# A change to a kernel

A Trainium2 kernel in raw Bass. Each change is traced through the code before it is run; then its result is given, and at the end why.

## The inputs

From the reference program:

~~~python
kernel_name = 'mk_decoder_preln_d4_seqx_r4_38baa7'
~~~

The reference program's inputs, by name, type and shape:

~~~text
x: float32 [16, 128, 256]
ctx_768: float32 [16, 128, 192]
L0_attn_Wq: float32 [256, 256]
L0_attn_bq: float32 [256]
L0_attn_Wk: float32 [256, 256]
L0_attn_bk: float32 [256]
L0_attn_Wv: float32 [256, 256]
L0_attn_bv: float32 [256]
L0_attn_Wo: float32 [256, 256]
L0_attn_bo: float32 [256]
L0_xattn_Wq: float32 [256, 256]
L0_xattn_bq: float32 [256]
L0_xattn_Wk: float32 [192, 256]
L0_xattn_bk: float32 [256]
L0_xattn_Wv: float32 [192, 256]
L0_xattn_bv: float32 [256]
L0_xattn_Wo: float32 [256, 256]
L0_xattn_bo: float32 [256]
L0_xattn_ln_gamma: float32 [256]
L0_xattn_ln_beta: float32 [256]
L0_ffn_Wr: float32 [256, 32]
L0_ffn_br: float32 [32]
L0_ffn_Wg_s: float32 [256, 128]
L0_ffn_bg_s: float32 [128]
L0_ffn_Wu_s: float32 [256, 128]
L0_ffn_bu_s: float32 [128]
L0_ffn_Wd_s: float32 [128, 256]
L0_ffn_bd_s: float32 [256]
L0_ffn_Wg: float32 [32, 256, 128]
L0_ffn_bg: float32 [32, 128]
L0_ffn_Wu: float32 [32, 256, 128]
L0_ffn_bu: float32 [32, 128]
L0_ffn_Wd: float32 [32, 128, 256]
L0_ffn_bd: float32 [32, 256]
L1_attn_W_q: float32 [256, 256]
L1_attn_W_k: float32 [256, 256]
L1_attn_W_v: float32 [256, 256]
L1_attn_W_o: float32 [256, 256]
L1_attn_centers: float32 [16, 64, 16]
L1_attn_log_scales: float32 [16, 64]
L1_attn_amplitudes: float32 [16, 64]
L1_xattn_Wq: float32 [256, 1024]
L1_xattn_Wk: float32 [192, 1024]
L1_xattn_Wv: float32 [192, 1024]
L1_xattn_Wo: float32 [1024, 256]
L1_xattn_bo: float32 [256]
L1_ffn_w_gate: float32 [1024, 256]
L1_ffn_w_up: float32 [1024, 256]
L1_ffn_w_down: float32 [256, 1024]
L2_attn_norm_w: float32 [256]
L2_attn_out_w_blk: float32 [256, 512]
L2_attn_out_b_blk: float32 [256]
L2_attn_f_in_w: float32 [1288, 256]
L2_attn_f_conv_w: float32 [768, 4]
L2_attn_f_conv_b: float32 [768]
L2_attn_f_dt_bias: float32 [8]
L2_attn_f_A_log: float32 [8]
L2_attn_f_D: float32 [8]
L2_attn_f_gnorm_w: float32 [512]
L2_attn_f_out_w: float32 [256, 512]
L2_attn_b_in_w: float32 [1288, 256]
L2_attn_b_conv_w: float32 [768, 4]
L2_attn_b_conv_b: float32 [768]
L2_attn_b_dt_bias: float32 [8]
L2_attn_b_A_log: float32 [8]
L2_attn_b_D: float32 [8]
L2_attn_b_gnorm_w: float32 [512]
L2_attn_b_out_w: float32 [256, 512]
L2_xattn_Wq: float32 [256, 512]
L2_xattn_Wk: float32 [192, 512]
L2_xattn_Wv: float32 [192, 512]
L2_xattn_Wout: float32 [512, 256]
L2_xattn_bout: float32 [256]
L2_ffn_Wg: float32 [256, 8]
L2_ffn_W1: float32 [8, 256, 512]
L2_ffn_W2: float32 [8, 512, 256]
L3_attn_proj_w: float32 [256, 256]
L3_attn_proj_b: float32 [256]
L3_attn_wq: float32 [16, 16, 16]
L3_attn_wk: float32 [16, 16, 16]
L3_xattn_Wq: float32 [256, 512]
L3_xattn_Wk: float32 [192, 512]
L3_xattn_Wv: float32 [192, 512]
L3_xattn_Wo: float32 [512, 256]
L3_xattn_bo: float32 [256]
L3_ffn_W_fc: float32 [1024, 256]
L3_ffn_b_fc: float32 [1024]
L3_ffn_A_fc: float32 [16, 256]
L3_ffn_B_fc: float32 [1024, 16]
L3_ffn_W_proj: float32 [256, 1024]
L3_ffn_b_proj: float32 [256]
L3_ffn_A_proj: float32 [16, 1024]
L3_ffn_B_proj: float32 [256, 16]
~~~

## The kernel

This version passes the check below. Parts that the changes do not touch are left out, as marked.

~~~python
from contextlib import ExitStack, contextmanager
import itertools
from itertools import count
import numpy as np
import concourse.bass as bass
from concourse import mybir
F32 = mybir.dt.float32
BF16 = mybir.dt.bfloat16
F32R = mybir.dt.float32r
I32 = mybir.dt.int32
ALU = mybir.AluOpType
ACT = mybir.ActivationFunctionType
AX = mybir.AxisListType
P = 128
BATCH, SEQ, DIM = 16, 128, 256
KD = DIM // P
# ... lines 17 to 19 left out
GT = GROUP * SEQ
TOKENS = BATCH * SEQ
# ... lines 22 to 32 left out
        self.side, self.coming, self.issued, self.mine = "left", [], [0, 0], 1
# ... lines 34 to 93 left out
        self.engine, self.sem, self.count = engine, sem, 0
# ... lines 95 to 98 left out
def load_part(pairs):
    part = Part("load", "loaded")
    @part.sync
    def _(sp, s):
        for dst, src in pairs:
            sp.dma_start(dst, src).then_inc(s["loaded"], 16)
        sp.wait_ge(s["loaded"], 16 * len(pairs))
        yield
    return part
def fetch_next(k, sp):
    for dst, src in k.coming:
        sp.dma_start(dst, src).then_inc(k.loaded[1 - k.mine], 16)
    k.issued[1 - k.mine] += len(k.coming)
    k.coming = []
def landed(k, engine):
    if k.due:
        engine.wait_ge(k.loaded[k.mine], 16 * k.due)
def landed_next(k, engine):
    engine.wait_ge(k.loaded[1 - k.mine], 16 * k.issued[1 - k.mine])
def land_part(k, late=()):
    part = Part("land", "late")
    @part.sync
    def _(sp, s):
        for dst, src in late:
            sp.dma_start(dst, src).then_inc(s["late"], 16)
# ... lines 124 to 131 left out
def gemm_part(k, title, jobs, banks=range(8)):
    nc = k.nc
    B = len(banks)
    place, counts = [], {"act": 0, "dve": 0}
    for _, _, _, engine, _ in jobs:
        place.append((engine, counts[engine]))
        counts[engine] += 1
    part = Part(title, "product_ready act_took dve_took")
# ... lines 140 to 173 left out
def keep_warm(k, bank, count):
    ones = k.ones[:, :].bitcast(BF16)
# ... lines 176 to 203 left out
def feature_jobs(dst, weights, source, rows, width, bias=None, n0=0):
# ... lines 205 to 235 left out
def norm_part(k, g, dst, banks=(0, 1), all_tokens=None):
    nc = k.nc
    part = Part("norm", "step measured rooted normed turned")
# ... lines 239 to 276 left out
def norm_phase(k, g, dst, all_tokens=None):
    side_by_side(k, (norm_part(k, g, dst, all_tokens=all_tokens), 1))
def sb(k, stack, name, shape, dtype=F32):
    k.names += 1
    return stack.enter_context(k.nc.sbuf_tensor(f"{name}_{k.names}", shape, dtype, side=k.side))
# ... lines 282 to 284 left out
    k.side = {"left": "right", "right": "left"}[mine]
    yield
    k.side = mine
# ... lines 288 to 306 left out
def l0_attn(k):
# ... lines 308 to 310 left out
    with ExitStack() as stack:
# ... lines 312 to 318 left out
        side = sb(k, stack, "side", [P, 2])
# ... lines 320 to 371 left out
        order, taken_by, banks = {}, [], []
# ... lines 373 to 388 left out
        with phase(k, "attention", names) as (block, s_):
# ... lines 390 to 487 left out
            def _(dve):
# ... lines 489 to 502 left out
                def take_value(job):
                    _, g, j = job
                    dve.wait_ge(s_["made"], order[job] + 1)
# ... lines 506 to 522 left out
                def normalise(g):
                    dve.wait_ge(s_["rooted"], g)
                    if g >= 2:
                        dve.wait_ge(s_["made"], order["x", g - 1, 1] + 1)
# ... lines 527 to 560 left out
            def _(act):
# ... lines 562 to 575 left out
                def take_job(job):
                    kind, g, i = job
                    act.wait_ge(s_["made"], order[job] + 1)
# ... lines 579 to 588 left out
                    else:
                        if g >= 2:
                            act.wait_ge(s_["made"], order["v", g - 2, GROUP - 1] + 1)
# ... lines 592 to 631 left out
def cross_attention(k, layer, heads, wo_name, bo_name, kept=None, ternary_ahead=False):
# ... lines 633 to 638 left out
    with ExitStack() as stack:
# ... lines 640 to 667 left out
        def place(n):
# ... lines 669 to 686 left out
        order = {("keys", 0, 0): 0, ("keys", 0, 1): 1} if kept is None else {}
# ... lines 688 to 694 left out
        with phase(k, "cross", names) as (block, s_):
            @block.sync
            def _(sp):
                if kept is not None:
                    sp.dma_start(kT[0][:, :, :], kept.keys[0]).then_inc(s_["keys_in0"], 16)
# ... lines 700 to 702 left out
                if kept is not None:
                    for half in range(1, HALVES):
                        if half >= 2:
                            sp.wait_ge(s_["scored"], GROUP * (half - 1))
                        sp.dma_start(kT[half % 2][:, :, :], kept.keys[half]).then_inc(s_[f"keys_in{half % 2}"], 16)
# ... lines 708 to 711 left out
            def _(pe):
                done = {"double": 0, "project": 0, "xturn": 0}
                def double_took(job):
                    kind, half, _ = job
                    if kept is None:
                        pe.wait_ge(s_["first_took"], order[job] + 1)
                        pe.wait_ge(s_["second_took"], order[job] + 1)
# ... lines 719 to 853 left out
            def _(dve):
# ... lines 855 to 868 left out
                def take_second(kind, half, i):
                    dve.wait_ge(s_["double_made"], order[kind, half, i] + 1)
# ... lines 871 to 881 left out
                def ternary_step(s):
                    ahead = k.ahead
                    if s in SIZED:
                        i = SIZED.index(s)
                        landed_next(k, dve)
                        v_.tensor_reduce(ahead.size[:, i, 0:1], ahead.flat[i], AX.X, ALU.add, apply_absolute_value=True).then_inc(s_["sized"], 1)
# ... lines 888 to 934 left out
            def _(act):
# ... lines 936 to 942 left out
                def take_first(kind, half, i):
                    act.wait_ge(s_["double_made"], order[kind, half, i] + 1)
# ... lines 945 to 1017 left out
class Kept:
    JOBS = [(kind, g, i) for g in range(GROUPS) for kind in ("keys", "values") for i in range(2)]
    PIECES = 3 * len(JOBS)
    def __init__(self, k, stack, layer, ring):
        nc = k.nc
        self.k, self.layer, self.RING = k, layer, ring
        self.keys, self.values = (nc.dram_tensor(f"{layer}_{m}", (GROUPS, P, 4 * 512), F32, kind="Internal").ap().rearrange(
# ... lines 1025 to 1040 left out
        job, part = divmod(number, 3)
# ... lines 1042 to 1063 left out
    def store(self, sp, job, staging):
        kind, g, i = self.JOBS[job]
        sp.wait_ge(self.took, job + 1)
        dst = (self.keys if kind == "keys" else self.values)[g][:, 2 * i:2 * i + 2, :]
        sp.dma_start(dst, staging[:, job % self.RING, :, :]).then_inc(self.stored[job % self.RING], 16)
# ... lines 1069 to 1074 left out
        self.flat = [w[:, :, :].rearrange("p a b -> p (a b)") for w in sources]
# ... lines 1076 to 1080 left out
def l0_xattn(k):
# ... lines 1082 to 1085 left out
    with ExitStack() as stack:
# ... lines 1087 to 1092 left out
        side = sb(k, stack, "side", [P, 2])
# ... lines 1094 to 1123 left out
        def jobs_of(s):
            g, jj = group_of(s), step_of(s)
            first, second, late = (), (), []
            if in_group(g):
                if jj < 2:
                    first, second = ("qk", g, 2 * jj), ("qk", g, 2 * jj + 1)
                elif jj == 2:
                    first, second = ("v", g, 0), ("v", g, 1)
                else:
                    first, second = ("k", g, 0), ("k", g, 1)
# ... lines 1134 to 1136 left out
            return first, second, late
# ... lines 1138 to 1143 left out
        order, taken_by, banks = {}, [], []
        for s_ in slots:
            first_, second_, late_ = jobs_of(s_)
            for job in (first_, second_, *late_):
                if job:
                    banks.append((6, 0, 1, 2, 3, 4, 5)[len(order) % 7] if s_ <= -2 else 6)
                    order[job] = len(order)
                    engine = reader[job[0]]
                    taken_by.append((engine, 1 + sum(1 for e_, _ in taken_by if e_ == engine)))
        def job_bank(job):
            return k.ps[:, banks[order[job]], :]
        def job_before(at):
            return max((n for n in range(at) if banks[n] == banks[at]), default=None)
        names = ("loaded step scored peaked exped summed scaled turned copied mixed taken projected yed made act_took dve_took "
                 "squared rooted inverted normed united k_united resided pool_step outer_normed outered cleared expert")
        with phase(k, "attention", names) as (block, s_):
            def job_took(engine, job):
                by, at = taken_by[order[job]]
# ... lines 1162 to 1168 left out
            def _(pe):
# ... lines 1170 to 1187 left out
                def make(job):
                    kind, g, i = job
                    at = order[job]
# ... lines 1191 to 1242 left out
                for s in slots:
                    first, second, late = jobs_of(s)
                    coming, here, done = 0 <= s + 1 < BATCH, 0 <= s < BATCH, 0 <= s - 1 < BATCH
                    turning = bool(first) and first[0] == "k"
# ... lines 1247 to 1251 left out
                    if turning:
                        make(first)
                    if coming:
                        score(s + 1, 1)
                    if first and not turning:
                        make(first)
# ... lines 1258 to 1262 left out
                    if second:
                        make(second)
# ... lines 1265 to 1274 left out
            def _(dve):
# ... lines 1276 to 1288 left out
                def take_job(job):
                    kind, g, i = job
                    dve.wait_ge(s_["made"], order[job] + 1)
                    if order[job] == order["qk", 0, 0]:
# ... lines 1293 to 1351 left out
                def unite_keys(g, which):
                    if g >= 1:
                        dve.wait_ge(s_["made"], order["k", g - 1, 1] + 1)
                    for j in which:
                        v_.tensor_scalar(unit[:, j, 1, :], qk[:, j, 1, :], inverse[:, 2 * j + 1:2 * j + 2], None, ALU.mult).then_inc(s_["k_united"], 1)
                def normalise(g):
                    if g >= 1:
                        dve.wait_ge(s_["made"], order["x", g - 1, 1] + 1)
# ... lines 1360 to 1384 left out
                for s in slots:
                    first, second, late = jobs_of(s)
# ... lines 1387 to 1402 left out
                    if first and reader[first[0]] == "dve":
                        take_job(first)
# ... lines 1405 to 1411 left out
                    if jj == 2 and s >= 0:
                        invert(s)
                        if in_group(group_of(s)):
                            unite_keys(group_of(s), (0, 1))
                            take_job(second)
# ... lines 1417 to 1424 left out
                    if second and reader[second[0]] == "dve" and not (jj == 2 and s >= 0):
                        take_job(second)
# ... lines 1427 to 1431 left out
            def _(act):
# ... lines 1433 to 1446 left out
                def take_job(job):
                    kind, g, i = job
                    act.wait_ge(s_["made"], order[job] + 1)
# ... lines 1450 to 1454 left out
                    else:
                        if g >= 2:
                            act.wait_ge(s_["made"], order["qk", g - 2, GROUP - 1] + 1)
                        last = nc.scalar.activation(xT[g % 2][:, i, :], job_bank(job), ACT.Copy)
                    last.then_inc(s_["act_took"], 1)
                for s in slots:
                    first, second, late = jobs_of(s)
                    coming, here = 0 <= s + 1 < BATCH, 0 <= s < BATCH
                    turning = (first, second) if first and first[0] == "k" else ()
                    if first == ("k", 0, 0):
# ... lines 1465 to 1489 left out
            def _(pool):
                g_ = nc.gpsimd
                link = Link(pool, s_["pool_step"])
                def unite(s, g):
                    pool.wait_ge(s_["inverted"], round_of(s) + 1)
                    if g >= 1:
                        pool.wait_ge(s_["made"], order["q", g - 1, 1] + 1)
# ... lines 1497 to 1523 left out
                for kept, source in zip(k.last_y[1:], (gamma, beta)):
# ... lines 1525 to 1539 left out
def l0_ffn(k):
    nc = k.nc
    E, TOP, INNER = 32, 8, 128
# ... lines 1543 to 1555 left out
    with ExitStack() as stack:
# ... lines 1557 to 1560 left out
        before = sb(k, stack, "before", [P, P])
# ... lines 1562 to 1564 left out
        first = a + b + [(before[:, :], k.w["before"]), (inner[0][:, :], k.w["inner4"]), (inner[1][:, :], k.w["inner8"]),
# ... lines 1566 to 1574 left out
        yield first
# ... lines 1576 to 1586 left out
        place = sb(k, stack, "place", [P, GROUP * TOP])
# ... lines 1588 to 1610 left out
        JOBS = (("x", 0, 0), ("x", 0, 1), ("route", 0), ("rank", 0), ("shift", 0), ("own", 0), ("choose", 0),
# ... lines 1612 to 1615 left out
        LATE_AT = dict(zip(LATE, (1, 2, 4, 16, 24, 32, 38)))
# ... lines 1617 to 1649 left out
        with phase(k, "experts", names) as (block, s), ExitStack() as more:
            for r in range(4):
                s[f"wrote{r}"] = more.enter_context(nc.semaphore(f"experts_wrote{r}"))
# ... lines 1653 to 1658 left out
            def _(sp):
# ... lines 1660 to 1665 left out
                for m in range(ALL + 7):
# ... lines 1667 to 1673 left out
                    if m >= 7:
# ... lines 1675 to 1677 left out
                        sp.dma_start(back_dram[g][sl(j - BEGIN[g]), :], tile_out[:, j % 4, :]).then_inc(s[f"wrote{j % 4}"], 16)
                for r in range(4):
                    sp.wait_ge(s[f"wrote{r}"], 16 * len(range(r, ALL, 4)))
            @block.gpsimd
            def _(pool):
# ... lines 1683 to 1700 left out
                for g in range(2):
                    for r in range(4):
                        pool.wait_ge(s[f"wrote{r}"], 16 * len(range(r, BEGIN[g] + TILES[g], 4)))
# ... lines 1704 to 1711 left out
            def _(pe):
                expert_of = {}
                def make(job):
# ... lines 1715 to 1724 left out
                    elif kind == "route":
                        if i == 0:
                            landed(k, pe)
                        for j in range(SIZES[i]):
# ... lines 1729 to 1732 left out
                            nc.tensor.matmul(out, k.ones[0:1, :], br[0:1, :], start=True, stop=False)
                            for kt in range(KD):
                                last = nc.tensor.matmul(out, xT[chunk][:, kt, sl(j % GROUP)], wr[:, kt, :], start=False, stop=kt == KD - 1)
                    elif kind == "rank":
# ... lines 1737 to 1739 left out
                        last = nc.tensor.matmul(bank[:, 256:256 + width], k.ones[:, :], mine[:, 0:width], start=True, stop=True)
# ... lines 1741 to 1744 left out
                    elif kind == "own":
                        last = nc.tensor.matmul(bank[0:1, 256:256 + TILES[i]], k.ones[0:E, 0:1], behind[0:E, 0:TILES[i]], start=True, stop=True)
# ... lines 1747 to 1755 left out
                def turn(m):
# ... lines 1757 to 1759 left out
                    if m % BATCHED == 0:
# ... lines 1761 to 1763 left out
                        _, values = nc.values_load_multi_w_load_instructions(
                            owner[0:1, m:m + count], engines=[mybir.EngineType.PE], min_val=0, max_val=E - 1,
                            skip_runtime_bounds_check_because="the owners are clamped to the last expert")
                        expert_of.update({m + j: value for j, value in enumerate(values)})
# ... lines 1768 to 1862 left out
            def _(dve):
# ... lines 1864 to 1923 left out
                def rank(g):
# ... lines 1925 to 1935 left out
                    link(v.tensor_tensor_scan(ends[:, 0, :], k.ones[:, 0:E], spare[:, :], 0.0, ALU.mult, ALU.add))
# ... lines 1937 to 1946 left out
                    for half, chunk in enumerate(CHUNKS[g]):
# ... lines 1948 to 1953 left out
                        link(v.tensor_reduce(place[:, :], is_it[:, :, :], AX.X, ALU.add))
                        v.tensor_copy(index_of(sl(chunk, GROUP)).rearrange("p t c -> p (t c)"), place[:, :]).then_inc(s["indexed"], 1)
# ... lines 1956 to 1966 left out
                def take(u):
                    dve.wait_ge(s["downed"], u + 1)
                    if is_tile(u):
                        if u >= 4:
                            dve.wait_ge(s[f"wrote{u % 4}"], 16 * (u // 4))
# ... lines 1972 to 2018 left out
def l2_ffn(k):
    nc = k.nc
    n = "L2_ffn_"
    E, INNER, TOP = 8, 512, TOKENS // 8
# ... lines 2023 to 2028 left out
    k.expert_back, k.tiles_back = back_dram, TILES
    with ExitStack() as stack:
# ... lines 2031 to 2033 left out
        same, earlier, before, inner, order = (sb(k, stack, m, [P, P]) for m in ("same", "earlier", "before", "inner", "order"))
        starts = sb(k, stack, "starts", [P, TILES, E])
        constants = [(bits, "bits"), (same, "same"), (earlier, "earlier"), (before, "before"), (inner, "inner"), (order, "order")]
        kept = k.kept["L3_xattn"]
        first = a + kept.tables(stack) + [(dst[:], k.w[m]) for dst, m in constants] + [(starts[:, :, :], k.w["starts"])]
        yield first + [(experts[:, e, :], k.w[n + "experts"][e]) for e in range(E)]
# ... lines 2040 to 2050 left out
        place = sb(k, stack, "place", [P, BATCH])
# ... lines 2052 to 2089 left out
        with phase(k, "route", names) as (block, s), ExitStack() as more:
# ... lines 2091 to 2093 left out
            def _(sp):
# ... lines 2095 to 2097 left out
                for i in range(TILES + 4):
# ... lines 2099 to 2104 left out
                    if i >= 4:
                        j = i - 4
                        sp.wait_ge(s["taken"], j + 1)
                        sp.dma_start(back_dram[sl(j), :], tile_out[:, j % 4, :]).then_inc(k.wrote[j % 4], 16)
# ... lines 2109 to 2117 left out
            def _(pe):
# ... lines 2119 to 2156 left out
                nc.tensor.matmul(total_bank, k.ones[:, :], mine[:, :], start=True, stop=True).then_inc(s["ranked"], 1)
# ... lines 2158 to 2160 left out
                _, expert_of = nc.values_load_multi_w_load_instructions(
                    owner_now[0:1, :], engines=[mybir.EngineType.PE], min_val=0, max_val=E - 1,
                    skip_runtime_bounds_check_because="the owners are clamped to the last expert")
# ... lines 2164 to 2228 left out
            def _(dve):
# ... lines 2230 to 2263 left out
                v.tensor_tensor_scan(places[:, :], k.ones[:, :], tied[:, :], 0.0, ALU.mult, ALU.add).then_inc(s["settled"], 1)
# ... lines 2265 to 2273 left out
                link(v.tensor_tensor(chosen[:, :], chosen[:, :], order[:, :], ALU.mult))
# ... lines 2275 to 2284 left out
                link(v.tensor_tensor_scan(ends[:, :], k.ones[:, 0:E], spare[:, 0, :], 0.0, ALU.mult, ALU.add))
# ... lines 2286 to 2290 left out
                link(v.tensor_reduce(place[:, :], by_token(slots), AX.X, ALU.add))
                v.tensor_copy(index[:, :], place[:, :]).then_inc(s["indexed"], 1)
# ... lines 2293 to 2302 left out
                def take(i):
                    dve.wait_ge(s["downed"], i + 1)
                    if i >= 4:
                        dve.wait_ge(k.wrote[i % 4], 16 * (i // 4))
# ... lines 2307 to 2319 left out
def l3_ffn(k):
# ... lines 2321 to 2329 left out
    with ExitStack() as stack:
# ... lines 2331 to 2359 left out
        with phase(k, "feed", names) as (block, s):
# ... lines 2361 to 2369 left out
            def _(pe):
# ... lines 2371 to 2373 left out
                def spread(which):
                    pe.wait_ge(s["maxed"], which + 1)
                    nc.tensor.matmul(k.ps[:, 5, 0:1], k.ones[0:1, 0:P], row_[:, which, 1:2], start=True, stop=True).then_inc(s["spread"], 1)
# ... lines 2377 to 2417 left out
                def down(at):
# ... lines 2419 to 2427 left out
                    for half in range(KD):
# ... lines 2429 to 2431 left out
                        for i, (w, moving) in enumerate(passes):
# ... lines 2433 to 2634 left out
def l1_attn(k):
    nc = k.nc
    H, D, C = 16, 16, 64
    PAIRS, T, R = H // 2, 2, 4
    VW, PW = D + 1, 2 * D
    n = "L1_attn_"
    yield []
    with ExitStack() as stack:
# ... lines 2643 to 2650 left out
        shift_parts, ones = sb(k, stack, "shift_parts", [P, PAIRS, P], BF16), sb(k, stack, "ones", [P, P], BF16)
# ... lines 2652 to 2658 left out
        TOP, LAST = 8, BATCH - GROUP
# ... lines 2660 to 2665 left out
        def slot_work(g):
            here, there = 0 <= g < GROUPS, 0 <= g + 1 < GROUPS
            work = []
            for i, kind in enumerate(("k", "k", "q", "q")):
# ... lines 2670 to 2688 left out
        JOBS = [w for g in SLOTS for w in slot_work(g) if w[0] != "round"]
# ... lines 2690 to 2699 left out
        with phase(k, "affinity", names) as (block, s):
# ... lines 2701 to 2708 left out
            def _(sp):
                for pairs, name in ((a, "wq_in"), (b, "wk_in"), (tables, "tables"), (c, "wv_in"), (d, "wo_in")):
                    for dst, src in pairs:
                        sp.dma_start(dst, src).then_inc(s[name], 16)
# ... lines 2713 to 2715 left out
            def _(pe):
                def sum_squares():
                    pe.wait_ge(s["squared_centers"], 1)
                    for t in range(T):
                        for r in range(R):
                            rows = sl(r, PAD)
                            nc.tensor.matmul(lengths[:, r, t:t + 1], squares[rows, t, :], k.ones[rows, 0:1], start=True, stop=True)
                            last = nc.tensor.matmul(key_lengths[:, r, t, :], k.ones[rows, :], squares[rows, t, :], start=True, stop=True)
                    last.then_inc(s["summed"], 1)
                def measure(work):
# ... lines 2726 to 2730 left out
                    if kind == "k":
                        for r in range(R):
                            every = shift_parts[:, R * t + r, :].unsqueeze(1).broadcast_to([P, GROUP, P])
                            nc.tensor.matmul(k.ps[:, r, :], ones[:, :], every, start=True, stop=False)
# ... lines 2735 to 2865 left out
            def _(dve):
                v = nc.vector
                link = Link(dve, s["step"])
                def prepare():
                    measure(1)
                    link(v.memset(ones[:, :], 0.0))
                    dve.wait_ge(s["tables"], 16 * len(tables))
                    v.tensor_tensor(squares, centers[:, :, :], centers[:, :, :], ALU.mult).then_inc(s["squared_centers"], 1)
                    for row in (0, 64, 96):
                        last = v.memset(ones[row:row + 1, :], 1.0)
# ... lines 2876 to 2928 left out
                def take(job):
# ... lines 2930 to 2932 left out
                    if kind == "v":
                        last = v.tensor_copy(values[g % 2][:, i, 0:H * VW].rearrange("p (h d) -> p h d", d=VW)[:, :, 0:D],
                                             source[:, 0:DIM].rearrange("p (h d) -> p h d", d=D))
                    elif kind == "project":
                        last = v.tensor_tensor(row(g, i), source[:, 0:DIM], row(g, i), ALU.add)
                    elif kind == "turn":
                        for side in range(2):
                            rows = sl(side, C)
                            found = source[rows, 0:2 * P].rearrange("p (a d) -> p a d", d=PAD)
                            by = amplitude[rows, :].unsqueeze(2).broadcast_to([C, PAIRS, D])
                            v.tensor_tensor(pooled[rows, i, :, sl(side, D)], found[:, :, 0:D], by, ALU.mult)
                            last = v.tensor_tensor(sums[rows, i, :, sl(side, D)], found[:, :, D:VW].broadcast_to([C, PAIRS, D]), by, ALU.mult)
# ... lines 2945 to 3019 left out
def l1_ffn(k):
# ... lines 3021 to 3028 left out
    with ExitStack() as stack:
# ... lines 3030 to 3047 left out
        flat = [w[:, :, :].rearrange("p a b -> p (a b)") for w in (wg, wu, wd)]
# ... lines 3049 to 3067 left out
        JOBS = [job for slot in range(-1, GROUPS + 1) for job in jobs_of(slot)]
# ... lines 3069 to 3077 left out
        with phase(k, "ternary", names) as (block, s):
# ... lines 3079 to 3084 left out
            def _(sp):
                for dst, src in c:
                    sp.dma_start(dst, src).then_inc(s["late_down"], 16)
                for dst, src in kept_tables:
                    sp.dma_start(dst, src).then_inc(s["late_context"], 16)
# ... lines 3090 to 3094 left out
            def _(pe):
                def context(slot):
                    if slot == 0:
                        pe.wait_ge(s["late_context"], 16 * len(kept_tables))
                    for job in kept_in(slot):
                        if job == 4 * slot:
                            first = JOBS.index(jobs_of(slot)[0])
                            for earlier in JOBS[max(0, first - 2):first]:
# ... lines 3103 to 3107 left out
                def make(job):
# ... lines 3109 to 3123 left out
                    elif job[0] == "spread":
                        pe.wait_ge(s["summed_down"], 1)
                        last = nc.tensor.matmul(out[:, 0:1], k.ones[:, :], size[:, 2, 0:1], start=True, stop=True)
# ... lines 3127 to 3148 left out
                def unit(g, m):
# ... lines 3150 to 3157 left out
                    for i, (out, sem) in enumerate(((gate_bank(u), s["gated"]), (up_bank(u), s["upped"]))):
# ... lines 3159 to 3173 left out
            def _(act):
# ... lines 3175 to 3177 left out
                def add_up(i, landed_, summed):
                    act.wait_ge(landed_, 16)
                    nc.scalar.activation(junk, flat[i], ACT.Abs, accum_out=size[:, i, 0:1]).then_inc(summed, 1)
# ... lines 3181 to 3212 left out
            def _(dve):
# ... lines 3214 to 3217 left out
                def make_ternary(i, spread):
                    link(v.tensor_scalar(size[:, i, 1:2], spread, 1.0 / (DIM * INNER), 1e-5, ALU.mult, ALU.max))
                    link(v.reciprocal(size[:, i, 2:3], size[:, i, 1:2]))
                    link(v.tensor_scalar(flat[i], flat[i], size[:, i, 2:3], MAGIC, ALU.mult, ALU.add))
                    link(v.tensor_scalar(flat[i], flat[i], MAGIC, 1.0, ALU.subtract, ALU.min))
                    v.tensor_scalar(ternary[i][:, :], flat[i], -1.0, None, ALU.max).then_inc(s["ternary"], 1)
# ... lines 3224 to 3309 left out
def l2_attn(k):
# ... lines 3311 to 3314 left out
    JOBS = CH + M
# ... lines 3316 to 3321 left out
    with ExitStack() as stack:
# ... lines 3323 to 3325 left out
        for d in ways:
            for name, shape in (("conv_w", [P, CH, TAPS]), ("conv_b", [P, CH]), ("D", [P, M]), ("mask", [P, P])):
# ... lines 3328 to 3336 left out
        with ExitStack() as inner:
# ... lines 3338 to 3394 left out
            def _(pool, s):
                landed(k, pool)
                nc.gpsimd.tensor_copy(ident[:, :], k.ident[:, :])
                for number, d in enumerate(ways):
# ... lines 3399 to 3405 left out
            def to_scaled(dst, scale):
                return lambda nc, engine, bank: nc.vector.tensor_scalar(dst, bank, scale, None, ALU.mult)
# ... lines 3408 to 3435 left out
        with phase(k, "scan", names) as (block, s):
# ... lines 3437 to 3441 left out
            def _(pe):
# ... lines 3443 to 3458 left out
                def sum_decays(g):
                    need(pe, "decayed", g + 1)
                    for number, d in enumerate(ways):
# ... lines 3462 to 3470 left out
                def enter(u, i):
# ... lines 3472 to 3487 left out
                    for number, (w, x, kt) in enumerate(passes):
# ... lines 3489 to 3542 left out
                def square_sums(u):
                    need(pe, "squared", SQUARINGS * (u + 1))
                    need(pe, "meant", u - 1)
                    for j in range(GROUP):
                        last = nc.tensor.matmul(k.ps[:, 7, 128 + GROUP * (u % 2) + j:129 + GROUP * (u % 2) + j], squares[:, 0, sl(j)],
                                                k.ones[:, 0:1], start=True, stop=True)
# ... lines 3549 to 3707 left out
            def _(dve):
# ... lines 3709 to 3801 left out
                def skip(u, m):
                    dve.wait_ge(s["mixed"], M * u + m + 1)
                    v.scalar_tensor_tensor(y[u % 2][:, m, :], conved[u % 2][:, m, :], small[way(u), "D"][:, m:m + 1],
# ... lines 3805 to 3843 left out
def l3_attn(k):
    nc = k.nc
    H, D = 16, 16
    QT = TOKENS // P
    PAIRS, TILE = H // 2, P // 2
    Q_PARTS, K_PARTS, PLACES = (0, 0, 1), (0, 1, 0), (0, D, 2 * D + 2)
    DEEP = 3 * D + 2
    VW = D + 1
    CHUNK = 512
    CHUNKS = TOKENS // CHUNK
    n = "L3_attn_"
    parts_dram = nc.dram_tensor("parts", (4 * DIM, TOKENS), F32, kind="Internal").ap()
    zero_rows = nc.dram_tensor("zero_rows", (2 * TOKENS // DIM, DIM), F32, kind="Internal").ap()
    with ExitStack() as stack:
# ... lines 3858 to 3865 left out
        queries = [sb(k, stack, f"queries{i}", [P, TOKENS], F32R) for i in range(2)]
        keys = [sb(k, stack, f"keys{i}", [P, TOKENS], F32R) for i in range(2)]
        xT = [k.xT, *(sb(k, stack, f"xT{i}", [P, KD, GT]) for i in range(1, GROUPS))]
        with ExitStack() as inner:
            flat = [sb(k, inner, f"flat{i}", [P, KD, GT]) for i in range(2)]
            parts = [sb(k, inner, f"parts{i}", [P, 2, 2 * KD, GT], F32R) for i in range(2)]
            expert_rows = sb(k, inner, "expert_rows", [P, BATCH, DIM])
            names = ("step measured rooted normed xturned x_act x_dve flat_made flat_took qk_made "
                     "first second stored0 stored1 lined zeroed_rows combined")
            with phase(k, "split", names) as (block, s):
                @block.sync
                def _(sp):
                    for r in range(4):
                        sp.wait_ge(k.wrote[r], 16 * len(range(r, k.tiles_back, 4)))
                    fetch_next(k, sp)
                    sp.dma_start(zero_rows[:, :], k.zeros[0:2 * TOKENS // DIM, :]).then_inc(s["zeroed_rows"], 16)
                    for g in range(GROUPS):
                        for part, ready in enumerate((s["first"], s["second"])):
                            for i in range(2 * KD):
                                sp.wait_ge(ready, 2 * KD * g + i + 1)
                                row0 = ((i // KD) * 2 + part) * DIM + (i % KD) * P
                                sp.dma_start(parts_dram[row0:row0 + P, sl(g, GT)],
                                             parts[g % 2][:, part, i, :].bitcast(F32)).then_inc(s[f"stored{g % 2}"], 16)
# ... lines 3889 to 3894 left out
                def _(pe):
# ... lines 3896 to 3911 left out
                        for m in range(KD):
                            for kt in range(KD):
                                last = nc.tensor.matmul(k.ps[:, 2 + m, :], wp[:, kt, sl(m)], xT[g][:, kt, :], start=kt == 0, stop=kt == KD - 1)
                            last.then_inc(s["flat_made"], 1)
                    def qk(g):
                        for i, (w, m) in enumerate((w, m) for w in (wq, wk) for m in range(KD)):
# ... lines 3918 to 3926 stand in the diff
                        if g + 1 < GROUPS:
                            turn(g + 1)
                        qk(g)
                @block.vector
                def _(dve):
                    link = Link(dve, s["step"])
# ... lines 3933 to 3939 left out
                                            ALU.subtract, ALU.mult).then_inc(s["normed"], 1)
                    def take_x(g):
                        dve.wait_ge(s["xturned"], g + 1)
                        v.tensor_copy(xT[g][:, 1, :], k.ps[:, 1, :]).then_inc(s["x_dve"], 1)
                    def subtract(g, i):
                        at = 2 * KD * g + i
# ... lines 3946 to 3952 stand in the diff
                        for t in range(GROUP * g, GROUP * g + GROUP):
                            last = v.scalar_tensor_tensor(k.x[:, t, :], expert_rows[:, t, :], k.share_back[:, t:t + 1], k.x[:, t, :], ALU.mult, ALU.add)
                        last.then_inc(s["combined"], 1)
                        dve.wait_ge(s["combined"], g + 1)
                    link(v.memset(values[:, :, :, :], 1.0))
                    combine(0)
# ... lines 3959 to 3971 left out
                def _(act):
# ... lines 3973 to 3978 left out
                    def take_flat(g):
                        for m in range(KD):
                            act.wait_ge(s["flat_made"], KD * g + m + 1)
                            if g >= 2:
                                act.wait_ge(s["qk_made"], 2 * KD * (g - 1))
                            nc.scalar.activation(flat[g % 2][:, m, :], k.ps[:, 2 + m, :], ACT.Identity,
                                                 bias=bp[:, m:m + 1]).then_inc(s["flat_took"], 1)
                    def split(g, i):
                        at = 2 * KD * g + i
# ... lines 3988 to 3994 stand in the diff
                        take_flat(g)
                        if g + 1 < GROUPS:
                            root(g + 1)
                            take_x(g + 1)
                        for i in range(2 * KD):
                            split(g, i)
                @block.gpsimd
                def _(pool):
                    for r in range(4):
                        pool.wait_ge(k.wrote[r], 16 * len(range(r, k.tiles_back, 4)))
# ... lines 4005 to 4015 stand in the diff
        TOTAL = UNITS * SPAN
        attn = sb(k, stack, "attn", [P, RING, CHUNK])
        head_values = sb(k, stack, "head_values", [P, 2, 2, QT, PAD])
        peaks = sb(k, stack, "peaks", [P, 2, 4, 2, CHUNKS])
        peak = sb(k, stack, "peak", [P, 2, 4, 2])
        peak_parts, peak_rows = (sb(k, stack, m, [P, 2, 4, 2, PAD]) for m in ("peak_parts", "peak_rows"))
        output = sb(k, stack, "output", [P, CHUNK])
        unturned = sb(k, stack, "unturned", [P, 4, 4, PAD])
        sums, fresh = sb(k, stack, "sums", [P, 4, 2, VW]), sb(k, stack, "fresh", [P, 4, 2, D])
        share = sb(k, stack, "share", [P, 4, 2])
        mixed_bank = k.ps[:, 7, :]
        steps = range(-LEAD, TOTAL + SPAN)
# ... lines 4028 to 4030 left out
        def row_at(n, i):
            r = (n + LEAD) // SPAN - 1
            return r if (n + LEAD) % SPAN == i and 0 <= r < UNITS else None
# ... lines 4034 to 4045 left out
        names = ("loaded0 loaded1 pool_step cleared fetched probed maxed peaked parted rows_turned raised scored read mixed outed "
                 "unturned summed shared added value_made value_took biased")
        with phase(k, "heads", names) as (block, s):
            loaded = [s[f"loaded{i}"] for i in range(2)]
            @block.sync
            def _(sp):
# ... lines 4052 to 4058 stand in the diff
                                sp.dma_start(dst[to:to + D, :].bitcast(F32), parts_dram[row0:row0 + D, :]).then_inc(loaded[pair % 2], 16)
                        to = TILE * a + 2 * D
                        sp.dma_start(queries[pair % 2][to:to + 2, :].bitcast(F32),
                                     zero_rows.rearrange("(r a) n -> r (a n)", r=2)).then_inc(loaded[pair % 2], 16)
            @block.tensor
            def _(pe):
# ... lines 4065 to 4069 left out
                def value(i):
                    if i >= SB:
                        pe.wait_ge(s["value_took"], i - SB + 1)
                    for o in range(2):
                        t = 2 * i + o
                        for kt in range(KD):
                            last = nc.tensor.matmul(k.ps[:, i % SB, sl(o, DIM)], xT[t // GROUP][:, kt, sl(t % GROUP)], wp[:, kt, :],
                                                    start=kt == 0, stop=kt == KD - 1)
                    last.then_inc(s["value_made"], 1)
                def score(n):
                    u, i = n // SPAN, n % SPAN
                    pair, c, kt, a = u // CHUNKS, u % CHUNKS, i // 2, i % 2
                    rows = slice(TILE * a, TILE * a + DEEP)
# ... lines 4083 to 4085 left out
                    nc.tensor.matmul(bank(("score", n)), keys[pair % 2][rows, sl(kt)], queries[pair % 2][rows, sl(c, CHUNK)],
                                     start=True, stop=True).then_inc(s["scored"], 1)
                def probe(p):
                    pair, t, c, a = p // (CHUNKS * SPAN), p // 8 % QT, p // 2 % 4, p % 2
                    rows = slice(TILE * a, TILE * a + DEEP)
                    if p % (CHUNKS * SPAN) == 0:
                        pe.wait_ge(loaded[pair % 2], 16 * 14 * (pair // 2 + 1))
                    if p >= PB and p % 2 == 0:
                        pe.wait_ge(s["maxed"], (p - PB) // 2 + 1)
                    last = nc.tensor.matmul(k.ps[:, SB + p % PB, :], queries[pair % 2][rows, sl(t)], keys[pair % 2][rows, sl(c, CHUNK)],
# ... lines 4096 to 4110 left out
                                                skip_group_check=True)
                    if half == 1:
                        last.then_inc(s["mixed"], 1)
                def unturn(u):
                    pe.wait_ge(s["outed"], u + 1)
                    slot_free(("unturn", u))
# ... lines 4117 to 4127 stand in the diff
                                probe(p)
                        if scored(n):
                            score(n)
                        if scored(4 * (n // 4 - 2)):
                            mix(n // 4 - 2, n % 4 // 2)
# ... lines 4133 to 4137 left out
            def _(dve):
# ... lines 4139 to 4157 left out
                def divide(u):
                    dve.wait_ge(s["summed"], u + 1)
                    v.reciprocal(share[:, :, :].unsqueeze(3), sums[:, :, :, D:VW]).then_inc(s["shared"], 1)
                for n in steps:
                    p = n + LEAD
# ... lines 4163 to 4172 left out
            def _(act):
# ... lines 4174 to 4178 left out
                def take_values(i):
                    act.wait_ge(s["value_made"], i + 1)
                    nc.scalar.activation(values[:, 2 * i:2 * i + 2, :, 0:D], k.ps[:, i % SB, :].rearrange("p (o h d) -> p o h d", o=2, d=D),
# ... lines 4182 to 4184 left out
                    if u >= 1:
                        act.wait_ge(s["unturned"], u)
                    nc.scalar.activation(output[:, :], mixed_bank, ACT.Copy).then_inc(s["outed"], 1)
                def take(u):
                    act.wait_ge(s["unturned"], u + 1)
                    if u >= 1:
# ... lines 4191 to 4196 stand in the diff
                    if scored(n):
                        exp(n)
                    if ended_at(n, OUT) is not None:
                        out(ended_at(n, OUT))
                    if ended_at(n, UNTURN) is not None:
                        take(ended_at(n, UNTURN))
            @block.gpsimd
            def _(pool):
# ... lines 4205 to 4223 left out
                def lay_rows(r):
                    pair, c = r // CHUNKS, r % CHUNKS
                    pool.wait_ge(s["rows_turned"], r + 1)
                    pool.wait_ge(loaded[pair % 2], 16 * 14 * (pair // 2 + 1))
# ... lines 4228 to 4230 left out
                    for a in range(2):
                        row0 = TILE * a + 2 * D
                        rows = queries[pair % 2][row0:row0 + 2, sl(c, CHUNK)].rearrange("p (b q t) -> p b q t", b=4, q=4)
# ... lines 4234 to 4243 left out
                def add(u):
                    pair, c = u // CHUNKS, u % CHUNKS
                    pool.wait_ge(s["shared"], u + 1)
                    g_.tensor_tensor(fresh[:, :, :, :], sums[:, :, :, 0:D], share[:, :, :].unsqueeze(3).broadcast_to([P, 4, 2, D]),
                                     ALU.mult).then_inc(s["added"], 1)
                    pool.wait_ge(s["added"], 2 * u + 1)
                    x = k.x[:, sl(c, 4), sl(pair, 2 * D)].rearrange("p b (a d) -> p b a d", a=2)
                    g_.tensor_tensor(x, x, fresh[:, :, :, :], ALU.add).then_inc(s["added"], 1)
                    done["added"] += 2
                def add_bias(i):
                    pool.wait_ge(s["value_took"], i + 1)
                    whole = values[:, 2 * i:2 * i + 2, :, 0:D]
                    g_.tensor_tensor(whole, whole, bp_all[:, :].rearrange("p (h d) -> p h d", d=D).unsqueeze(1).broadcast_to([P, 2, H, D]),
# ... lines 4257 to 4263 left out
                for n in steps:
                    if n + LEAD < TOTAL and (n + LEAD) % SPAN == SPAN - 1:
                        part((n + LEAD) // SPAN)
# ... lines 4267 to 4274 left out
def lay_out_rest(i, w):
# ... lines 4276 to 4298 left out
    w["order"] = np.broadcast_to(np.repeat(np.arange(8, 0, -1, dtype=np.float32), BATCH), (P, P))
# ... lines 4300 to 4334 left out
    for number, d in enumerate("fb"):
# ... lines 4336 to 4340 left out
        w[m + "D"] = columns(np.repeat(i[m + "D"], 64))
# ... lines 4342 to 4350 left out
def layers(k):
# ... lines 4352 to 4356 left out
    for i, stage in enumerate(stages):
# ... lines 4358 to 4365 left out
        k.side = ("left", "right")[i % 2]
        next(stage, None)
def first_loads(k):
    w = k.w
    x = w["x"].rearrange("b t d -> t b d")
    with phase(k, "load", "loaded") as (block, s):
        @block.sync
        def _(sp):
            first = [(k.x[:, 0:GROUP, :], x[:, 0:GROUP, :]), (k.ident[:, :], w["ident"]), (k.ones[:, :], w["ones"])]
            for dst, src in first:
                sp.dma_start(dst, src).then_inc(s["loaded"], 16)
# ... lines 4377 to 4379 left out
            sp.wait_ge(s["loaded"], 16 * len(first))
def build(nc, w, out):
    with ExitStack() as stack:
# ... lines 4383 to 4385 left out
        k.ps = stack.enter_context(nc.psum_tensor("ps", [P, 8, 512], F32))
        k.x = sb(k, stack, "x", [P, BATCH, DIM])
        k.ctxT = sb(k, stack, "ctxT", [P, 2, TOKENS])
        k.zeros = sb(k, stack, "zeros", [P, DIM])
        k.routed = [nc.dram_tensor(f"routed_rows{g}", (t * P, DIM), F32, kind="Internal").ap() for g, t in enumerate((63, 95, 63))]
# ... lines 4391 to 4399 left out
        k.ones = sb(k, stack, "ones", [P, P])
# ... lines 4401 to 4407 left out
        k.wrote = [stack.enter_context(nc.semaphore(f"wrote{r}")) for r in range(4)]
        k.loaded = [stack.enter_context(nc.semaphore(f"tables_loaded{i}")) for i in range(2)]
# ... lines 4410 to 4422 left out
def wo_order(a, heads, width):
    per = P // width
    order = [(u // per * 4 + i) * per + u % per for u in range(heads // 4) for i in range(4)]
    return a.reshape(heads, width, -1)[order].reshape(heads * width, -1)
def lay_out(i):
    i = {n: np.asarray(a) for n, a in i.items()}
    w = {"x": i["x"], "ctxT": i["ctx_768"].reshape(TOKENS, CTX).T,
         "ident": np.eye(P, dtype=np.float32), "ones": np.ones((P, P), np.float32)}
# ... lines 4431 to 4438 left out
    w["side"] = np.tile(np.repeat(np.eye(2, dtype=np.float32), 16, axis=0), (4, 1))
# ... lines 4440 to 4456 left out
~~~

## The check

Each version is built for the chip and then run in the instruction-level simulator with its race detector on. The run must end, and the outputs must be finite and agree with the reference within bounds. A version can fail by a data race, a semaphore race, a deadlock, NaN or inf, wrong values, a read of memory that it has not written, or a refusal by the build. The simulator fills memory that was never written with NaN and refuses most reads of bytes that still belong to an earlier tile. The race detector takes semaphore waits and drains, with what follows from them, as order. Queue order serves between TensorE's matmuls and transposes, except in the row-tile case below; on another engine it does not order a compute instruction's write after an earlier compute instruction's read, whatever the distance. It also counts as data races, when nothing orders them, two engines on one PSUM bank and 32-partition quadrant, reads included; two matmuls from different row tiles of one tiling mode into one bank and quadrant; and two Pool instructions in which different Q7 cores both read or both write the same 16 partitions, the cores being counted from each operand's start partition. A wait on an engine's compute instruction covers its earlier compute instructions. Most reads of SBUF or PSUM bytes last written under another tensor's name are refused, padding included.

## Change 1, to the kernel above

~~~diff
--- before.py
+++ after.py
@@ -3918,9 +3918,9 @@
                             if i < KD:
                                 pe.wait_ge(s["flat_took"], KD * g + m + 1)
                             at = 2 * KD * g + i
-                            if at >= 2:
-                                pe.wait_ge(s["second"], at - 1)
-                            nc.tensor.matmul(k.ps[:, 6 + i % 2, :], w[:, m, :], flat[g % 2][:, m, :], start=True, stop=True).then_inc(s["qk_made"], 1)
+                            if g >= 1:
+                                pe.wait_ge(s["second"], at - 2 * KD + 1)
+                            nc.tensor.matmul(k.ps[:, 4 + i, :], w[:, m, :], flat[g % 2][:, m, :], start=True, stop=True).then_inc(s["qk_made"], 1)
                     turn(0)
                     for g in range(GROUPS):
                         project(g)
@@ -3946,7 +3946,7 @@
                         dve.wait_ge(s["first"], at + 1)
                         if g >= 2:
                             dve.wait_ge(s[f"stored{g % 2}"], 16 * 2 * 2 * KD * (g // 2))
-                        v.tensor_tensor(parts[g % 2][:, 1, i, :], k.ps[:, 6 + i % 2, :], parts[g % 2][:, 0, i, :].bitcast(F32),
+                        v.tensor_tensor(parts[g % 2][:, 1, i, :], k.ps[:, 4 + i, :], parts[g % 2][:, 0, i, :].bitcast(F32),
                                         ALU.subtract).then_inc(s["second"], 1)
                     def combine(g):
                         dve.wait_ge(k.gathered[2 + g], 16 * GROUP)
@@ -3988,7 +3988,15 @@
                         act.wait_ge(s["qk_made"], at + 1)
                         if g >= 2:
                             act.wait_ge(s[f"stored{g % 2}"], 16 * 2 * 2 * KD * (g // 2))
-                        nc.scalar.activation(parts[g % 2][:, 0, i, :], k.ps[:, 6 + i % 2, :], ACT.Copy).then_inc(s["first"], 1)
+                        nc.scalar.activation(parts[g % 2][:, 0, i, :], k.ps[:, 4 + i, :], ACT.Copy).then_inc(s["first"], 1)
+                    for r in range(4):
+                        act.wait_ge(k.wrote[r], 16 * len(range(r, k.tiles_back, 4)))
+                    for i in range(2):
+                        for side in range(2):
+                            row0 = TILE * side + 2 * D
+                            nc.scalar.activation(keys[i][row0:row0 + 2, :], k.ones[row0:row0 + 2, 0:1].broadcast_to([2, TOKENS]),
+                                                 ACT.Copy).then_inc(s["lined"], 1)
+                    act.wait_ge(s["lined"], 4)
                     root(0)
                     take_x(0)
                     for g in range(GROUPS):
@@ -4005,11 +4013,6 @@
                     for t in range(BATCH):
                         nc.gpsimd.indirect_dma_start(expert_rows[:, t, :], None, k.expert_back[:, :],
                                                      bass.IndirectOffsetOnAxis(k.place_back[:, t:t + 1], 0)).then_inc(k.gathered[2 + t // GROUP], 16)
-                    for i in range(2):
-                        for side in range(2):
-                            row0 = TILE * side + 2 * D
-                            nc.gpsimd.memset(keys[i][row0:row0 + 2, :].bitcast(F32), 1.0).then_inc(s["lined"], 1)
-                    pool.wait_ge(s["lined"], 4)
         RING, SPAN, LEAD = 16, 2 * QT, 48
         SB, PB = 3, 4
         UNITS = PAIRS * CHUNKS
@@ -4052,7 +4055,9 @@
                 for pair in range(PAIRS):
                     if pair >= 2:
                         sp.wait_ge(s["scored"], CHUNKS * SPAN * (pair - 1))
-                    for a in range(2):
+                    if pair == 1:
+                        sp.wait_ge(loaded[0], 16 * 14)
+                    for a in range(2 if pair else 1):
                         for side, (dst, order) in enumerate(((queries[pair % 2], Q_PARTS), (keys[pair % 2], K_PARTS))):
                             for place, part in zip(PLACES, order):
                                 row0, to = (side * 2 + part) * DIM + (2 * pair + a) * D, TILE * a + place
@@ -4117,11 +4122,11 @@
                     for b in range(4):
                         last = nc.tensor.transpose(bank(("unturn", u))[:, sl(b)], output[:, sl(b)], k.ident[:, :])
                     last.then_inc(s["unturned"], 1)
-                for i in range(4):
+                for i in range(6):
                     value(i)
                 for n in steps:
-                    if n < 16 - LEAD and n % 4 == 0:
-                        value(4 + (n + LEAD) // 4)
+                    if n in (8 - LEAD, 24 - LEAD):
+                        value(6 + (n + LEAD) // 16)
                     if n % 2 == 0:
                         for p in (n + LEAD, n + LEAD + 1):
                             if p < TOTAL:
@@ -4191,6 +4196,12 @@
                         act.wait_ge(s["summed"], u)
                     nc.scalar.activation(unturned[:, :, :, :].rearrange("p b a w -> p (b a w)"), bank(("unturn", u)),
                                          ACT.Copy).then_inc(s["read"], 1)
+                for side, (dst, order) in enumerate(((queries[0], Q_PARTS), (keys[0], K_PARTS))):
+                    for place, part in zip(PLACES, order):
+                        row0, to = (side * 2 + part) * DIM + D, TILE + place
+                        act.dma_start(dst[to:to + D, :].bitcast(F32), parts_dram[row0:row0 + D, :]).then_inc(loaded[0], 16)
+                act.dma_start(queries[0][TILE + 2 * D:TILE + 2 * D + 2, :].bitcast(F32),
+                              zero_rows.rearrange("(r a) n -> r (a n)", r=2)).then_inc(loaded[0], 16)
                 for i in range(QT // 2):
                     take_values(i)
                 for n in steps:
~~~

### Trace

1. Hunks in diff order.
- PE `qk(g)`: output moves from bank `6 + i % 2` to `4 + i`. The wait on `second` becomes `at - 2 * KD + 1`, only for `g >= 1`.
- DVE `subtract`: reads bank `4 + i`.
- ACT `split`: reads bank `4 + i`. Ahead of `root(0)`, ACT waits on `k.wrote`, writes rows 32–33 and 96–97 of `keys[0]` and `keys[1]` from `k.ones`, and waits `lined` for 4.
- Pool: the four memsets of those rows and the `lined` wait go.
- SP in "heads": pair 0 loads only `a = 0`, and pair 1 first waits `loaded[0]` for 224.
- PE in "heads": `value(0..5)` go up front, and values 6 and 7 come at steps -40 and -24.
- ACT in "heads": seven DMAs into `queries[0]` and `keys[0]` for `a = 1`, incrementing `loaded[0]`.

2. Banks in "split". KD = 256 // 128 = 2, so i runs 0..3 and the banks are 4, 5, 6, 7. `project` writes `k.ps[:, 2 + m, :]`, banks 2 and 3. `take_x` on DVE reads bank 1. Do 4 and 5 have another user in this phase? Part of PE's body (3896 to 3911) is left out, and no printed line of the phase uses 4 or 5.

3. Reuse of a bank in `qk`. For g = 0 there is no wait: each of four banks is written once. For g = 1, i = 0, at = 4, the wait is `second >= 1`, and increment 1 is `subtract(0, 0)`, the last reader of bank 4. For at = 7 the wait is 4, `subtract(0, 3)`, bank 7. For g = 3, i = 3, at = 15, the wait is 12, which is at = 11, bank 7 again. Could ACT still be reading? `subtract` itself waits `first >= at + 1`, so ACT's read of that bank came earlier. ACT and DVE on one bank are ordered by the same wait, and ACT reads only after `qk_made >= at + 1`. This closes.

4. Does the looser PE pacing expose another buffer? `flat[g % 2]` for g >= 2 is rewritten after `qk_made >= 2 * KD * (g - 1)`: for g = 2 that is 4, all of group 0's matmuls. Banks 2 and 3 for `project(g + 1)` follow `qk(g)`, which waits `flat_took >= KD * g + m + 1` for m = 0, 1, so ACT has read both. `xT[g]` has a separate buffer per group. `parts[g % 2]` keeps the `stored` wait: at g = 2, 16 * 8 = 128, which is group 0's eight stores. Nothing relied on the old distance of two in the printed lines.

5. The new ACT writes to `keys`. D = 16, TILE = 64, so row0 = 32 and 96. Both are quadrant starts with two partitions. The input `k.ones[row0:row0 + 2, 0:1].broadcast_to([2, TOKENS])` sits on the same partitions with a zero step along 2048 elements; dim 0 still steps one row. The output is F32R, as are the `parts` tiles that ACT already writes with `ACT.Copy`. The Trainium skill puts ACTIVATE's free size at up to 64K in SBUF, so 2048 is legal. `k.ones` was filled in `first_loads` and waited there, and no printed line writes it afterwards.

6. Who owned those bytes before? The stores of `tile_out` may still be reading the old space; their completion is `k.wrote`. ACT waits `16 * len(range(r, k.tiles_back, 4))` on all four r, the same totals as SP and Pool use, so the order that Pool had is now ACT's own. Could the wait hang? The stores were issued by SP in the preceding "route" phase, so they depend on nothing ACT still has to do.

7. `lined`. Four ACT increments, one wait for 4 on ACT; Pool's increments are gone, so only one source remains. The four writes are disjoint. The heads-phase readers are in a later block, and PE's rows 0..49 and 64..113 include 32–33 and 96–97, still equal to 1.0. The removed Pool wait guarded nothing else printed: the gathers increment `k.gathered[2 + g]`, which `combine` waits on.

8. Split loading of pair 0. Per `a`: three queries parts, three keys parts, one `zero_rows` copy, 7 in all. SP posts 7 * 16 = 112 and ACT 7 * 16 = 112, so `loaded[0]` reaches 224 = `16 * 14`, the value that `probe(0)` and `lay_rows(0)` wait for. Addresses for a = 1, pair 0: `row0 = (side * 2 + part) * DIM + D`, `to = 64 + place` with places 0, 16, 34, and zero rows at 96–97. These equal the old formula with a = 1. `zero_rows` has 2 * 2048 / 256 = 16 rows, viewed as [2, 2048], matching the target.

9. Can mixed sources on `loaded[0]` satisfy a wait early? The Trainium skill warns that in-flight DMAs sharing a semaphore make an intermediate count ambiguous. Here 224 is the whole sum, reachable only when all fourteen have landed. Next round's increments come at pair 2, after `scored >= CHUNKS * SPAN * 1` = 128. Score work follows PE's wait for 224, and SP itself waited for 224 at pair 1, so SP's later increments are ordered behind ACT's. Then 448 is again a complete sum. Pair 1 uses `loaded[1]`, SP alone.

10. DRAM sources for ACT's DMAs. `parts_dram` and `zero_rows` are written by SP in "split". The closing SP lines (3889 to 3894) are left out; ACT's reads are in the same later block as SP's own, so they depend on whatever ends that phase. `queries[0]` and `keys[0]` upper rows are not touched by SP's a = 0 rows 0..49. The old `lined` writes at 96–97 of keys are not a target of the keys DMAs (64–95, 98–113).

11. Values. QT = 16, so i runs 0..7 and banks are i % 3. LEAD = 48: at n = -40, n + LEAD = 8, `value(6 + 8 // 16)` = 6; at n = -24, 24 gives `value(7)`. All eight occur once, in order. `value(3)` waits `value_took >= 1`, `value(5)` for 3, `value(6)` for 4, `value(7)` for 5. ACT takes in order, so each bank's previous content is taken first.

12. Deadlock through the later values? ACT takes all eight before `for n in steps`. `value(7)` follows probes up to p = 23, and probe 22 waits `maxed >= (22 - 4) // 2 + 1` = 10 from DVE. Maxing needs only probes so far as printed (DVE's loop is partly left out). `probe(0)` needs ACT's DMAs, which are issued before `take_values(0)`. ACT's `exp` starts at n >= 0, and the rows of r = 0 start at n + LEAD = 32 by `row_at`, after 24. So the cycle does not close.

13. Banks 0–2 against the first slots: the first score is at n = 0, so n + LEAD = 48, after `value(7)` in PE order. `slot_free` is left out. The last values per bank are still 6, 7, 5 in banks 0, 1, 2, so counts that served before still mean the same takes. Probes use banks 3..6 and the mix bank 7, away from values.

14. Weighing: no fault was found. The riskiest new access is ACT's half of pair 0's loads sharing `loaded[0]`; it is closed by the full-sum wait `16 * 14` and SP's added `sp.wait_ge(loaded[0], 16 * 14)`. The remaining doubt is an unseen user of banks 4 or 5 in "split" or an unseen link from DVE to ACT before step 24. The forecast is a pass.

Verdict before the run: it passes the check (chance of passing: 86 in 100).

### Result

The version passed the check. It also gave the right result on a Trainium2 chip.

## Why change 1 passed

A near version failed with a data race:

~~~text
RaceCondition: Single-core race (core 0)
WRITE(keys0_325) without proper synchronization with prior op READ(tile_out_318) that updates wrote2 to 96, but this WRITE only waited on wrote2 >= 80. The prior op is SDMA packets on HWDGE queue of SP (qSPDynamicHW) engines 0,1,2,3,4,5,6,7,8,9,10,11,12,13,14,15 (#655 on engine 0).
Prior Instruction I-31419 :  SP DMACopy wait:S[experts_taken]>=23 out=[dt.float32@back_rows_set+720896:[[256, 128], [1, 256]]] in=[dt.float32@tile_out_318_set+512:[[1024, 128], [1, 256]]] queue=qSPDynamicHW mode=Copy oob_is_err=True cce_op=AluOpType.bypass single_packet=False ant_dge_precooked=True  update:S[wrote2]+=16
[cut]
~~~

From that version to this one:

~~~diff
--- before.py
+++ after.py
@@ -3990,4 +3990,6 @@
                             act.wait_ge(s[f"stored{g % 2}"], 16 * 2 * 2 * KD * (g // 2))
                         nc.scalar.activation(parts[g % 2][:, 0, i, :], k.ps[:, 4 + i, :], ACT.Copy).then_inc(s["first"], 1)
+                    for r in range(4):
+                        act.wait_ge(k.wrote[r], 16 * len(range(r, k.tiles_back, 4)))
                     for i in range(2):
                         for side in range(2):
@@ -4054,4 +4056,6 @@
                     if pair >= 2:
                         sp.wait_ge(s["scored"], CHUNKS * SPAN * (pair - 1))
+                    if pair == 1:
+                        sp.wait_ge(loaded[0], 16 * 14)
                     for a in range(2 if pair else 1):
                         for side, (dst, order) in enumerate(((queries[pair % 2], Q_PARTS), (keys[pair % 2], K_PARTS))):
~~~

The easiest place to break was the new ACT write `nc.scalar.activation(keys[i][row0:row0 + 2, :], ...)`. The space given to `keys` was used by an earlier phase's `tile_out`, whose stores SP may still be draining. What keeps it right is `act.wait_ge(k.wrote[r], 16 * len(range(r, k.tiles_back, 4)))` for all four r, ahead of the writes.

The near version lacks that loop. It also lacks `sp.wait_ge(loaded[0], 16 * 14)`, but the message does not concern that semaphore, so this run says nothing about that wait. Its message names a write to `keys0_325` against a read of `tile_out_318` by SP's DMA, which raises `wrote2` to 96 while the write had only `wrote2 >= 80` behind it. The store waits for 23 takes, so it is tile j = 22: slot 22 % 4 = 2, the sixth store on `wrote2`, 6 * 16 = 96. The 80 likely comes from DVE's `dve.wait_ge(k.wrote[i % 4], 16 * (i // 4))` at i = 22, which covers the slot's earlier stores only. The printed part of the message does not name the writing instruction, but the loop is the only added wait on `k.wrote`, and it stands directly ahead of ACT's fill of `keys[0]`.

Before the change the same rows were filled by Pool's `memset`, and Pool waited for the full `k.wrote` totals at the head of its block; that protected them. The rule, that a reused byte is free at the earlier DMA read's full completion count and not at a lower one, comes from the message and from the DMA skill page's full increment.

The trace in hindsight. The forecast was right. Step 6 decided it: it asked who owned the bytes and closed on ACT's own `k.wrote` waits, which is what the near version's message confirms. Recounted: banks 4 to 7 and the waits 1, 4 and 12 of step 3, the 128 of step 4, 7 * 16 twice for 224 in step 8, 128 scores in step 9, and the takes 1, 3, 4, 5 and `maxed` 10 in steps 11 and 12.

Steps 2, 10, 12 and 13 rested partly on left-out lines; the pass settles for the simulator the doubts about another user of banks 4 and 5, the DRAM sources, the late values and the slots. The chip run gave the right result too. Step 14 ranked `loaded[0]` riskiest, while the near run broke at the point of step 6.

To carry over. When a fill of freshly allocated SBUF moves to another engine, check that the new engine is ordered after the full count of the DMAs that may still read the old bytes, by its own wait as here or by a signal from an engine that waited.
